# A change to a kernel

A Trainium2 kernel in raw Bass. Each change is traced through the code before it is run; then its result is given, and at the end why.

## The inputs

The reference program's inputs, by name, type and shape:

~~~text
L0_attn_x: float32 [2, 4096, 256]
L0_attn_pos_phases: float32 [4096, 256]
L0_attn_Wpv: float32 [256, 256]
L0_attn_bpv: float32 [256]
L0_attn_Wk: float32 [256, 256]
L0_attn_bk: float32 [256]
L0_attn_Wkv: float32 [256, 256]
L0_attn_bkv: float32 [256]
L0_attn_Wg1: float32 [512, 256]
L0_attn_bg1: float32 [256]
L0_attn_Wg2: float32 [256, 1]
L0_attn_bg2: float32 [1]
L0_attn_Wb1: float32 [256, 128]
L0_attn_bb1: float32 [128]
L0_attn_Wb2: float32 [128, 2]
L0_attn_bb2: float32 [2]
L0_attn_ln_g: float32 [256]
L0_attn_ln_b: float32 [256]
L0_attn_Wo: float32 [256, 256]
L0_attn_bo: float32 [256]
L0_ffn_Wq: float32 [256, 512]
L0_ffn_bq: float32 [512]
L0_ffn_K1: float32 [64, 32]
L0_ffn_K2: float32 [64, 32]
L0_ffn_W_up: float32 [16384, 256]
L0_ffn_W_down: float32 [16384, 256]
~~~

## The kernel

This version passes the check below. Parts that the changes do not touch are left out, as marked.

~~~python
from contextlib import ExitStack
from concourse import mybir
from concourse.alu_op_type import AluOpType as ALU
F32, F32R, F16, BF16, U16 = mybir.dt.float32, mybir.dt.float32r, mybir.dt.float16, mybir.dt.bfloat16, mybir.dt.uint16
ACT = mybir.ActivationFunctionType
AX = mybir.AxisListType
P = 128
D = 256
KD = D // P
HEADS = 8
NSQ = 64
TOPK = 10
LISTS = 2 * HEADS
SLOTS = HEADS * TOPK
NQ, NR = P, NSQ * NSQ // P
C = 256
NT = C // P
# ... lines 18 to 20 left out
BLK = C // BLOCKS
# ... lines 22 to 27 left out
NPAIR = 27
LAG = 3
WD_SLOTS = 4
AT_GATES = 1
POOL_PARTS = 13
WIDE = 3
# ... lines 34 to 36 left out
CA = 512
TA = CA // P
MAGIC = 12582912.0
TWO_PI = (6.28125, 0.0019350051879882812, 3.0199159819567534e-07)
PI = 3.1415925
def attention_phase(nc, ctx, sems, seqs, length, x_dram, x1_dram, w):
    sb = lambda name, shape, dt=F32: ctx.enter_context(nc.sbuf_tensor(name, shape, dt))
# ... lines 44 to 51 stand in the diff
    zeros = sb("a_zeros", [P, KD])
    wo = sb("a_wo", [P, KD, D])
    wg2 = sb("a_wg2", [P, KD])
    wb2 = sb("a_wb2", [P, 2])
    cols = sb("a_cols", [P, 7])
    head_b = sb("a_head_b", [P, 3])
# ... lines 58 to 62 left out
    ph = sb("a_ph", [P, TA * D])
    turns = sb("a_turns", [P, TA * D])
    cs = sb("a_cs", [P, 2, TA, 2, D])
    x = sb("a_x", [P, 4, TA, D])
    xn = sb("a_xn", [P, 4, TA, D])
    xT = sb("a_xT", [P, 4, 2, KD, CA + 1], F32R)
# ... lines 69 to 71 left out
    keysh = sb("a_keysh", [P, 2, TA, 2, D])
    key_end = sb("a_key_end", [1, seqs, 2, D])
    gh = sb("a_gh", [P, 3, CA])
    z = sb("a_z", [P, TA, 3])
    zmax = sb("a_zmax", [P, TA])
    den = sb("a_den", [P, 2, TA])
    gates = sb("a_gates", [P, 2, TA])
# ... lines 79 to 85 stand in the diff
    lnT = sb("a_lnT", [P, KD, CA])
    y = sb("a_y", [P, TA, D])
    stat = sb("a_stat", [P, 3, TA, 6])
    mv = sb("a_mv", [P, 3, TA, 2])
    rstd = sb("a_rstd", [P, 3, TA])
    tbank = [ps("a_ps_t0"), ps("a_ps_t1")]
    fbank = [ps("a_ps_f0"), ps("a_ps_f1")]
    pbank = [ps("a_ps_p0"), ps("a_ps_p1")]
    cbank = [ps("a_ps_c0"), ps("a_ps_c1")]
    flat = cs[0:3, :, :, :, :].rearrange("p a t s d -> p (a t s d)")
    brow, brest, bsum = (flat[:, i * 5 * D:(i + 1) * 5 * D] for i in range(3))
    bpart = prod[0:3, :, :, :, :].rearrange("p a b c d -> p (a b c d)")[:, 0:3 * 5 * D // 2].bitcast(BF16).rearrange(
# ... lines 98 to 103 left out
    weights_in = sem("a_weights_in")
    x_in = [sem(f"a_x_in{i}") for i in range(4)]
    ph_in = sem("a_ph_in")
    keysh_in = [sem(f"a_keysh_in{i}") for i in range(2)]
    key_end_in = [sem(f"a_key_end_in{i}") for i in range(seqs)]
    x1_out = sem("a_x1_out")
# ... lines 110 to 117 stand in the diff
    turns_done, reduce_done, clamp_done = (sem(f"a_{n}") for n in ("turns", "reduce", "clamp"))
    xT_lo_done, u_done, prod_done, blend_done = (sem(f"a_{n}") for n in ("xT_lo", "u", "prod", "blend"))
    z_done, zmax_done, zshift_done, den_done, recip_done, gate_done = (
        sem(f"a_{n}") for n in ("z", "zmax", "zshift", "den", "recip", "gate"))
# ... lines 122 to 141 stand in the diff
        def load(n):
            if n >= 4:
                sp.wait_ge(x1_done, n - 3)
            sp.dma_start(x[:, n % 4, :, :], rows_of(x_dram, where(n)[2])).then_inc(x_in[n % 4], 16)
        load(0)
        by_k = lambda a: a.rearrange("(k p) n -> p k n", p=P)
        for dst, src in ((ident[:, :], w["ident"]), (tri[:, :], w["tri"]), (last_row[:, :], w["last_row"]), (ones[:, :], w["ones"]),
                         (whole_proj[:, :, 0:D], by_k(w["wpv"])), (whole_proj[:, :, D:2 * D], by_k(w["wkv"])),
                         (whole_proj[:, :, 2 * D:3 * D], by_k(w["wk"])), (whole_g1, by_k(w["wg1"])), (whole_b1, by_k(w["wb1"])),
                         (wo[:, :, :], by_k(w["wo"])), (wg2[:, :], w["wg2"]), (wb2[:, :], w["wb2"]), (cols[:, :], w["cols"]),
# ... lines 152 to 163 stand in the diff
            sp.wait_ge(key_done, n + 1)
            if n >= 2:
                sp.wait_ge(u_done, (n - 1) * TA)
            for dst, src in ((keysh[1:113, slot, :, :, :], key[0:112, slot, :, :, :]),
                             (keysh[113:128, slot, :, :, :], key[112:127, slot, :, :, :]),
                             (keysh[0:1, slot, 1:TA, :, :], key[127:128, slot, 0:TA - 1, :, :])):
# ... lines 170 to 176 stand in the diff
            sp.wait_ge(x1_done, n + 1)
            sp.dma_start(rows_of(x1_dram, where(n)[2]), y[:, :, :]).then_inc(x1_out, 16)
        for n in range(-2, chunks + 1):
            if has(n + 2):
                if n + 2 > 0:
                    load(n + 2)
                load_phases(n + 2)
            if has(n + 1):
                shift_keys(n + 1)
            if has(n - 1):
                store(n - 1)
        sp.wait_ge(x1_out, 16 * chunks)
    def pool_program(pool):
# ... lines 190 to 199 stand in the diff
                pool.wait_ge(norm_done[i], n)
            G.tensor_scalar(rstd[:, i, :], mv[:, i, :, 1], EPS, None, ALU.add).then_inc(eps_done[i], 1)
            pool.wait_ge(eps_done[i], n + 1)
            pool.wait_ge(constants, 1)
            G.tensor_tensor(rstd[:, i, :], rstd[:, i, :], minus_half[:, :], ALU.pow).then_inc(rstd_done[i], 1)
        def gather_terms(n, t):
            g = n * TA + t
            i = g % 2
            pool.wait_ge(prod_done, g + 1)
            if g >= 2:
                pool.wait_ge(blend_done, g - 1)
            G.tensor_tensor(ret[:, i, :, :], prod[:, i, :, 0, :], prod[:, i, :, 1, :], ALU.add).then_inc(ret_done, 1)
# ... lines 212 to 217 stand in the diff
            G.tensor_tensor(zmax[:, :], zmax[:, :], minus_half[:, :], ALU.pow).then_inc(groot_done, 1)
        def add_input(n):
            pool.wait_ge(norm_done[2], n + 1)
# ... lines 221 to 234 stand in the diff
            if has(n):
                gather_terms(n, 3)
            if has(n + 1):
                gate_root(n + 1)
            if has(n - 1):
                add_input(n - 1)
    def pe_program(pe):
        def f_freed(use):
            n, i = divmod(use, 7)
            if i < 2:
                pe.wait_ge(tanh_done, 2 * n + i + 1)
            elif i < 5:
                pe.wait_ge(hidden_done, 3 * n + i - 1)
            elif i == 5:
                pe.wait_ge(z_done, n + 1)
            else:
                pe.wait_ge(gcum_done, n + 1)
# ... lines 252 to 256 left out
        def values(n, t):
            g = n * TA + t
            bank = pbank[g % 2]
            pe.wait_ge(xT_lo_done, 2 * n + 2)
            pe.wait_ge(w_low_done, 1)
            pe.wait_ge(bias_done, 8)
            pe.wait_ge(constants, 1)
            if g >= 2:
                pe.wait_ge(u_done, g - 1)
            T.matmul(bank[:, :], ones3[:, :], bsplit[:, 0:2 * D], start=True, stop=False)
            for k in range(KD):
                for i, (wp, xp) in enumerate(three(lambda p: wproj[:, p, k, 0:2 * D],
                                                   lambda p: xT[:, n % 4, p, k, 1 + t * P:1 + (t + 1) * P])):
                    mm = T.matmul(bank[:, :], xp, wp, start=False, stop=k == KD - 1 and i == 2)
            mm.then_inc(values_pe, 1)
        def turn_x(n):
            for k in range(KD):
                bank = tbank[1 - k]
                pe.wait_ge(norm_done[0], n + 1)
                pe.wait_ge(weights_in, 16 * N_WEIGHTS)
                if n >= 3:
                    pe.wait_ge(y_done, 2 * (n - 3) + k + 1)
                elif n >= 1:
                    pe.wait_ge(xT_lo_done, 2 * (n - 1) + k + 1)
                for t in range(TA):
# ... lines 282 to 301 stand in the diff
                bank = f_bank(n, half)
                pe.wait_ge(xT_lo_done, 2 * n + 2)
                pe.wait_ge(w_low_done, 1)
                pe.wait_ge(bias_done, 8)
                pe.wait_ge(constants, 1)
                T.matmul(bank[:, 0:D], ones3[:, :], bsplit[:, 2 * D:3 * D], start=True, stop=False, skip_group_check=True)
                T.matmul(bank[:, D:2 * D], ones3[:, :], bsplit[:, 2 * D:3 * D], start=False, stop=False, skip_group_check=True)
                for i in range(2):
                    t = 2 * half + i
                    for k in range(KD):
                        for part, (wp, xp) in enumerate(three(lambda p: wproj[:, p, k, 2 * D:3 * D],
                                                              lambda p: xT[:, n % 4, p, k, 1 + t * P:1 + (t + 1) * P])):
                            mm = T.matmul(bank[:, i * D:(i + 1) * D], xp, wp, start=False,
                                          stop=i == 1 and k == KD - 1 and part == 2, skip_group_check=True)
                mm.then_inc(keys_pe, 1)
        def gating(n):
            slot = n % 4
            for m in range(3):
                bank = f_bank(n, 2 + m)
                pe.wait_ge(before_done, n + 1)
                tok = lambda first, k: lambda p: xT[:, slot, p, k, first:first + CA]
# ... lines 323 to 329 left out
                for i, (a, c) in enumerate(parts):
                    mm = T.matmul(bank[:, :], a, c, start=i == 0, stop=i == len(parts) - 1)
                mm.then_inc(hidden_pe, 1)
        def turn_blend(n):
            for k in range(KD):
                bank = tbank[1 - k]
                pe.wait_ge(norm_done[1], n + 1)
                if n + 2 < chunks:
# ... lines 338 to 340 left out
                for t in range(TA):
                    mm = T.transpose(bank[:, t * P:(t + 1) * P], bl[:, n % 2, t, k * P:(k + 1) * P], ident[:, :])
                mm.then_inc(lnT_pe, 1)
        def logits(n):
            bank = f_bank(n, 5)
            pe.wait_ge(hidden_done, 3 * n + 3)
            for t in range(TA):
                tok = slice(t * P, (t + 1) * P)
                for m in range(2):
                    T.matmul(bank[:, 3 * t:3 * t + 1], gh[:, m, tok], wg2[:, m:m + 1], start=m == 0, stop=m == 1)
                mm = T.matmul(bank[:, 3 * t + 1:3 * t + 3], gh[:, 2, tok], wb2[:, :], start=True, stop=True)
            mm.then_inc(logits_pe, 1)
        def project_out(n):
            for half in range(2):
                bank = tbank[1 - half]
                pe.wait_ge(lnT_done, 2 * n + 2)
                pe.wait_ge(bias_done, 8)
                T.matmul(bank[:, :], ones3[:, :], bsplit[:, 3 * D:5 * D], start=True, stop=False, skip_group_check=True)
                for i in range(2):
                    t = 2 * half + i
                    for k in range(KD):
                        mm = T.matmul(bank[:, i * D:(i + 1) * D], lnT[:, k, t * P:(t + 1) * P], wo[:, k, :],
                                      start=False, stop=i == 1 and k == KD - 1, skip_group_check=True)
                mm.then_inc(wo_pe, 1)
        def gate_sums(n):
            j, b, _ = where(n)
# ... lines 367 to 380 stand in the diff
            if has(n):
                values(n, 0)
                values(n, 1)
            if has(n + 1):
                turn_x(n + 1)
            if has(n):
                sums(n, 0)
            if has(n + 1):
                keys(n + 1)
            if has(n):
                values(n, 2)
                sums(n, 1)
                values(n, 3)
# ... lines 394 to 397 left out
            if has(n + 1):
                logits(n + 1)
            if has(n):
                sums(n, 2)
            if has(n - 1):
                project_out(n - 1)
            if has(n):
                sums(n, 3)
            if has(n + 1):
                gate_sums(n + 1)
    def act_program(act):
        act.wait_ge(weights_in, 16 * N_WEIGHTS)
        for parts, whole in pairs:
            op = S.copy(parts[:, 0, :, :], whole)
        op.then_inc(w_high_done, 1)
        def turn_x(n):
            j, b, _ = where(n)
            slot = n % 4
            for k in range(KD):
                act.wait_ge(xT_pe, 2 * n + k + 1)
                if n >= 4:
                    act.wait_ge(values_pe, (n - 3) * TA)
                S.copy(xT[:, slot, 0, k, 1:CA + 1], tbank[1 - k][:, :]).then_inc(xT_hi_done, 1)
# ... lines 421 to 436 stand in the diff
                if n:
                    act.wait_ge(key_done, n)
                S.activation(th[:, 2 * half:2 * half + 2, :], fbank[(7 * n + half) % 2][:, :].rearrange("p (t d) -> p t d", t=2),
                             ACT.Tanh).then_inc(tanh_done, 1)
        def gating(n):
            for m in range(3):
                act.wait_ge(hidden_pe, 3 * n + m + 1)
                if n:
                    act.wait_ge(logits_pe, n)
                S.activation(gh[:, m, :], fbank[(7 * n + 2 + m) % 2][:, :], ACT.Gelu, bias=cols[:, m:m + 1]).then_inc(hidden_done, 1)
        def key_waves(n):
            slot = n % 2
            act.wait_ge(tanh_done, 2 * n + 2)
            S.activation(tha[:, :, :], th[:, :, :], ACT.Abs).then_inc(th_abs_done, 1)
            act.wait_ge(th_abs_done, n + 1)
            act.wait_ge(constants, 1)
            act.wait_ge(w_low_done, 1)
# ... lines 454 to 460 stand in the diff
            for k in range(KD):
                act.wait_ge(lnT_pe, 2 * n + k + 1)
                if n:
                    act.wait_ge(wo_pe, 2 * n)
                S.activation(lnT[:, k, :], tbank[1 - k][:, :], ACT.Identity, bias=cols[:, 5 + k:6 + k],
                             scale=cols[:, 3 + k:4 + k]).then_inc(lnT_done, 1)
        def gate_exp(n):
# ... lines 468 to 507 stand in the diff
        op.then_inc(w_low_done, 1)
        V.tensor_copy(bpart[:, 0, :], brow).then_inc(bias_done, 1)
        dve.wait_ge(bias_done, 1)
        V.tensor_tensor(brest, brow, bpart[:, 0, :], ALU.subtract).then_inc(bias_done, 1)
        dve.wait_ge(bias_done, 2)
        V.tensor_copy(bpart[:, 1, :], brest).then_inc(bias_done, 1)
        dve.wait_ge(bias_done, 3)
        V.tensor_tensor(brest, brest, bpart[:, 1, :], ALU.subtract).then_inc(bias_done, 1)
        dve.wait_ge(bias_done, 4)
        V.tensor_copy(bpart[:, 2, :], brest).then_inc(bias_done, 1)
        dve.wait_ge(bias_done, 5)
        V.tensor_scalar(bsum, bpart[:, 0, :], row_mask[:, 0:1], None, ALU.mult).then_inc(bias_done, 1)
        dve.wait_ge(bias_done, 6)
        V.scalar_tensor_tensor(bsum, bpart[:, 1, :], row_mask[:, 1:2], bsum, ALU.mult, ALU.add).then_inc(bias_done, 1)
        dve.wait_ge(bias_done, 7)
        V.scalar_tensor_tensor(bsplit[:, :], bpart[:, 2, :], row_mask[:, 2:3], bsum, ALU.mult, ALU.add).then_inc(bias_done, 1)
        def aggregate(i, n):
            dve.wait_ge(stats_done[i], n + 1)
            if n:
                dve.wait_ge(norm_done[i], n)
            for t in range(TA):
                op = V.bn_aggr(mv[:, i, t, :], stat[:, i, t, :])
            op.then_inc(aggr_done[i], 1)
# ... lines 531 to 559 stand in the diff
            g = n * TA + t
            dve.wait_ge(ret_pos_done, g + 1)
            if n >= 2:
                dve.wait_ge(norm_done[1], n - 1)
            V.scalar_tensor_tensor(bl[:, n % 2, t, :], ret[:, g % 2, 1, :], fac[:, n % 2, 1, t:t + 1], ret[:, g % 2, 0, :],
                                   ALU.mult, ALU.add).then_inc(blend_done, 1)
        def turn_x(n):
            for k in range(KD):
                dve.wait_ge(xT_hi_done, 2 * n + k + 1)
                V.tensor_tensor(xT[:, n % 4, 1, k, 1:CA + 1], tbank[1 - k][:, :],
                                xT[:, n % 4, 0, k, 1:CA + 1].bitcast(F32), ALU.subtract).then_inc(xT_lo_done, 1)
        def gate_factors(n):
            dve.wait_ge(groot_done, n + 1)
            V.scalar_tensor_tensor(z[:, :, 1:3], z[:, :, 1:3], 1.0 / 16, den[:, 1, :].unsqueeze(2).to_broadcast([P, TA, 2]),
                                   ALU.mult, ALU.mult).then_inc(zscale_done, 1)
# ... lines 575 to 578 left out
            V.tensor_tensor(fac[:, n % 2, 1, :], z[:, :, 2], zmax[:, :], ALU.mult).then_inc(fac_done, 1)
# ... lines 580 to 587 left out
        def moments_in(n):
            dve.wait_ge(x_in[n % 4], 16 * (n // 4 + 1))
            if n:
                dve.wait_ge(aggr_done[0], n)
            for t in range(TA):
                op = V.bn_stats(stat[:, 0, t, :], x[:, n % 4, t, :])
# ... lines 594 to 614 stand in the diff
            for t in range(TA):
                op = scaled(1, bl[:, n % 2, t, :], bl[:, n % 2, t, :], t)
            op.then_inc(norm_done[1], 1)
        def norm_in(n):
            dve.wait_ge(rstd_done[0], n + 1)
            if n >= 4:
# ... lines 621 to 624 left out
        def gate_values(n):
            bank = fbank[(7 * n + 5) % 2]
            dve.wait_ge(logits_pe, n + 1)
            if n:
                dve.wait_ge(fac_done, n)
            V.tensor_tensor(z[:, :, :], bank[:, 0:3 * TA].rearrange("p (t c) -> p t c", c=3),
                            head_b[:, :].unsqueeze(1).to_broadcast([P, TA, 3]), ALU.add).then_inc(z_done, 1)
# ... lines 632 to 634 left out
            V.tensor_scalar(z[:, :, 0], z[:, :, 0], -1.0, None, ALU.mult)
            V.tensor_tensor(z[:, :, 1:3], z[:, :, 1:3], zmax[:, :].unsqueeze(2).to_broadcast([P, TA, 2]),
                            ALU.subtract).then_inc(zshift_done, 1)
            dve.wait_ge(exp_done, n + 1)
# ... lines 639 to 643 left out
            if n >= 2:
                dve.wait_ge(u_done, (n - 1) * TA)
                dve.wait_ge(gcum_pe, n - 1)
            V.tensor_copy(gates[:, n % 2, :], den[:, 0, :]).then_inc(gate_done, 1)
        def project_out(n):
            for half in range(2):
                dve.wait_ge(wo_pe, 2 * n + half + 1)
# ... lines 651 to 661 left out
        def gate_sums(n):
            bank = fbank[(7 * n + 6) % 2]
            dve.wait_ge(gcum_pe, n + 1)
            V.tensor_copy(gcum[:, n % 4, :], bank[:, 0:TA]).then_inc(gcum_done, 1)
            dve.wait_ge(gcum_done, n + 1)
            V.tensor_scalar(zmax[:, :], gcum[:, n % 4, :], 1.0, None, ALU.max).then_inc(gmax_done, 1)
# ... lines 668 to 672 left out
        for n in range(-2, chunks + 1):
# ... lines 674 to 679 left out
                turn_x(n + 1)
            if has(n):
                gate_factors(n)
            if has(n - 1):
                blend_moments(n - 1)
            if has(n):
                back(n, 0)
            if has(n + 2):
                moments_in(n + 2)
                reduce_phases(n + 2)
            if has(n - 1):
                blend_norm(n - 1)
            if has(n):
                terms(n, 2)
            if has(n + 2):
                norm_in(n + 2)
            if has(n):
                back(n, 1)
# ... lines 698 to 719 left out
    return x1_out, 16 * chunks
def experts_phase(nc, ctx, sems, chunks, x1_dram, out_dram, w, x1_written):
    sb = lambda name, shape, dt: ctx.enter_context(nc.sbuf_tensor(name, shape, dt))
    ps = lambda name: ctx.enter_context(nc.psum_tensor(name, [P, 512], F32))
    sem = lambda name: sems.enter_context(nc.semaphore(name))
    T, V, S, G = nc.tensor, nc.vector, nc.scalar, nc.gpsimd
# ... lines 726 to 735 left out
    keys = sb("b_keys", [P, 256], F32)
    wup = sb("b_wup", [P, NR, D], F32)
    x1 = sb("b_x1", [P, NT, D], F32)
    x1t = sb("b_x1t", [P, NT, D], F32)
    xT = sb("b_xT", [P, KD, C], F32)
# ... lines 741 to 804 left out
    xT_done, xT_hi_done, q_done, score_done, exp_done, picked_done, gateT_done, ghi_done = (
        sem(f"b_{n}") for n in ("xT", "xT_hi", "q", "score", "exp", "picked", "gateT", "ghi"))
    gates_done, wd_hi_done, gelu_done, rid_done, minus_qid_done, distance_done, ohq_act_done = (
        sem(f"b_{n}") for n in ("gates", "wd_hi", "gelu", "rid", "minus_qid", "distance", "ohq_act"))
    xT_pe, q_pe, score_pe, picks_pe, picked_pe, gate_pe, gates_pe, down_pe, up_pe = (
        sem(f"b_{n}_pe") for n in ("xT", "q", "score", "picks", "picked", "gate", "gates", "down", "up"))
    N_CONSTS = 6
    has = lambda m: 0 <= m < chunks
# ... lines 813 to 815 left out
    for m in range(-3, chunks):
# ... lines 817 to 825 left out
    def twice(v):
        return v.unsqueeze(2).to_broadcast([SLOTS, C, 2])
    def whole_slot(n):
        return wd_split[n % WD_SLOTS][:, :, :, :, :].rearrange("p a k r q -> p (a k r q)").bitcast(F32)
    def sp_program(sp):
        for dst, src in ((ident, w["ident"]), (ident16, w["ident16"]), (pair_no, w["pair_no"]),
                         (keys, w["keys"]), (bq, w["bq"])):
            sp.dma_start(dst[:, :], src).then_inc(consts_in, 16)
        sp.dma_start(minus_q, w["minus_q"]).then_inc(consts_in, 16)
        sp.dma_start(wq[:, :, :], w["wq"].rearrange("(k p) n -> p k n", p=P)).then_inc(wq_in, 16)
        def load(m):
            if m:
                sp.wait_ge(xT_pe, m)
            sp.wait_ge(*x1_written)
            sp.dma_start(x1[:, :, :], x1_view[m]).then_inc(x1_in, 16)
        def load_wdown():
            sp.dma_start(wdown, w["wdown"].rearrange("(k p) r q -> p k r q", p=P)).then_inc(wdown_in, 16)
        def keep_parts(half):
            for p in range(half * PAIRS_R // 2, (half + 1) * PAIRS_R // 2):
                sp.wait_ge(wd_lo_done, p + 1)
                sp.dma_start(wd_dram[p], whole_slot(p)).then_inc(wd_out[p % WD_SLOTS], 16)
        def parts_kept():
            sp.dma_start(wup[:, :, :], w["wup"]).then_inc(wup_in, 16)
            for i in range(WD_SLOTS):
                sp.wait_ge(wd_out[i], 16 * len(range(i, PAIRS_R, WD_SLOTS)))
        def load_residual(m):
            if m:
                sp.wait_ge(res_done, m)
            else:
                sp.wait_ge(q_no_done, 1)
            sp.dma_start(x1t[:, :, :], x1_view[m]).then_inc(x1t_in, 16)
        def store(m):
            sp.wait_ge(res_done, m + 1)
            sp.dma_start(out_view[m], y[:, :, :]).then_inc(out_done, 16)
        def load_down(m, p):
            n = m * PAIRS_R + p
            if n >= WD_SLOTS:
                sp.wait_ge(down_pe, n - WD_SLOTS + 1)
            sp.dma_start(whole_slot(n), wd_dram[p]).then_inc(wd_in[n % WD_SLOTS], 16)
        load(0)
        load_wdown()
        for m in range(-3, chunks + 1):
# ... lines 868 to 880 left out
        sp.wait_ge(out_done, 16 * chunks)
    def pool_program(pool):
        G.memset(gelu_in[:, :], 0.0)
        G.memset(one[:, :], 1.0)
        G.memset(minus_half[:, :], -0.5).then_inc(half_set, 1)
        def low_x(m):
            pool.wait_ge(xT_hi_done, m + 1)
            G.tensor_tensor(xT_lo[:, m % 3, :, :], xT[:, :, :], xT_hi[:, m % 3, :, :].bitcast(F32),
                            ALU.subtract).then_inc(xT_lo_done, 1)
        def root(i, m):
# ... lines 891 to 893 left out
            G.tensor_scalar(rstd[:, i, :], mv[:, i, :, 1], EPS, None, ALU.add).then_inc(eps_done[i], 1)
            pool.wait_ge(eps_done[i], m + 1)
            pool.wait_ge(half_set, 1)
            G.tensor_tensor(rstd[:, i, :], rstd[:, i, :], minus_half[:, :], ALU.pow).then_inc(rstd_done[i], 1)
        def add_input(m):
            pool.wait_ge(x1t_in, 16 * (m + 1))
            pool.wait_ge(norm_done[1], m + 1)
            G.tensor_tensor(y[:, :, :], y[:, :, :], x1t[:, :, :], ALU.add).then_inc(res_done, 1)
        def low_down(p):
            slot = wd_split[p % WD_SLOTS]
            pool.wait_ge(wd_hi_done, p + 1)
            G.tensor_tensor(slot[:, 1, :, :, :], wdown[:, :, 2 * p:2 * p + 2, :], slot[:, 0, :, :, :].bitcast(F32),
                            ALU.subtract).then_inc(wd_lo_done, 1)
        def mix(m, p):
            pool.wait_ge(gelu_done, m * PAIRS_R + p + 1)
            pool.wait_ge(gates_done, GROUPS * (m + 1))
            G.tensor_tensor(hid[:, p % 4, :, :], hid[:, p % 4, :, :], gates[:, 2 * p:2 * p + 2, :], ALU.mult).then_inc(mix_done, 1)
        def norm_in(m):
            pool.wait_ge(rstd_done[0], m + 1)
            for t in range(NT):
                op = G.tensor_scalar(x1[:, t, :], x1[:, t, :], mv[:, 0, t, 0:1], rstd[:, 0, t:t + 1], ALU.subtract, ALU.mult)
            op.then_inc(norm_done[0], 1)
        def onehots(m, p):
            tok = slice(p * 5, min(p * 5 + 5, BLK))
# ... lines 918 to 921 left out
            G.tensor_tensor(ohq[:, tok, :].rearrange("p n (a b) -> p n a b", a=16),
                            oh16[:, tok, :].unsqueeze(3).to_broadcast(shape),
                            oh8[:, tok, :].unsqueeze(2).to_broadcast(shape), ALU.mult).then_inc(ohq_pool_done, 1)
        def low_gates(m):
# ... lines 926 to 928 left out
            G.tensor_tensor(glo[:, :, :], twice(gateT[:, :]), ghi[:, :, :], ALU.subtract).then_inc(glo_done, 1)
        def pair_numbers(m):
# ... lines 931 to 933 left out
            for a0, na, nb, off in PAIRS:
                for a in range(a0, a0 + na) if nb > 1 else ():
                    first = off + (a - a0) * nb
                    G.tensor_tensor(cid[:, :, first:first + nb, :], id1[:, :, a, :].unsqueeze(2).to_broadcast([P, HEADS, nb, NT]),
                                    id2[:, :, 0:nb, :], ALU.add)
            a0, na, nb, off = PAIRS[-1]
            G.tensor_tensor(cid[:, :, off:off + na, :], id1[:, :, a0:a0 + na, :],
                            id2[:, :, 0:1, :].to_broadcast([P, HEADS, na, NT]), ALU.add).then_inc(cid_done, 1)
        for m in range(-3, chunks + 1):
# ... lines 943 to 964 left out
    def pe_program(pe):
# ... lines 966 to 976 left out
        def gate_matrix(m, b):
# ... lines 978 to 984 left out
            for g in range(b * BLOCK_GROUPS, (b + 1) * BLOCK_GROUPS):
                bank = fill(("gates", m, g))
                for n in range(GROUP):
                    tok = g * GROUP + n
                    for part in range(2):
                        mm = T.matmul(bank[:, n * NR:(n + 1) * NR], ohq[:, tok, :], ohr[:, b % 2, tok - b * BLK, part, :],
                                      start=part == 0, stop=part == 1)
                mm.then_inc(gates_pe, 1)
        def turn_x(m):
# ... lines 994 to 999 left out
            for k in range(KD):
                for t in range(NT):
                    mm = T.transpose(mbank[0][:, k * C + t * P:k * C + (t + 1) * P], x1[:, t, k * P:(k + 1) * P], ident[:, :])
            mm.then_inc(xT_pe, 1)
        def sum_picks(m):
# ... lines 1005 to 1009 left out
            for c in range(0, NPAIR, WIDE):
                mm = T.matmul(rows, ident16[:, :], pk[:, :, c:c + WIDE, :], start=c == 0, stop=c == NPAIR - WIDE)
            mm.then_inc(picks_pe, 1)
        def turn_picks(m):
            pe.wait_ge(picked_done, m + 1)
            pe.wait_ge(xT_done, min(m + 2, chunks))
            for t in range(NT):
                for c in range(WIDE):
                    mm = T.matmul(mbank[0][0:SLOTS, t * P:(t + 1) * P], picked[:, :, c, t], ident16[:, :],
                                  start=c == 0, stop=c == WIDE - 1)
            mm.then_inc(picked_pe, 1)
        def turn_gates(m):
            pe.wait_ge(gate_done, m + 1)
            pe.wait_ge(picked_done, m + 1)
            for t in range(NT):
                mm = T.transpose(mbank[1][0:SLOTS, t * P:(t + 1) * P], gate[:, t, :], ident[:, :])
            mm.then_inc(gate_pe, 1)
        def queries(m):
            pe.wait_ge(xT_done, m + 1)
            pe.wait_ge(wq_in, 16)
            for half in range(2):
                bank = fill(("q", m, half))
                for j in range(2):
                    for k in range(KD):
                        n = 2 * half + j
                        mm = T.matmul(bank[:, j * C:(j + 1) * C], wq[:, k, n * P:(n + 1) * P], xT[:, k, :],
                                      start=k == 0, stop=k == KD - 1)
                mm.then_inc(q_pe, 1)
        def scores(m):
            for half in range(2):
                pe.wait_ge(q_done, 2 * m + half + 1)
                for t in range(NT):
                    bank = fill(("score", m, 2 * half + t))
                    for j in range(2):
                        mm = T.matmul(bank[:, j * 256:(j + 1) * 256], qT[:, 2 * half + j, t * P:(t + 1) * P], keys[:, :],
                                      start=True, stop=True)
                    mm.then_inc(score_pe, 1)
        def down(m, p):
# ... lines 1048 to 1053 left out
            for j in range(2):
                parts = [(wd[:, w_part, k, j, :], x_part[:, m % 3, k, :]) for k in range(KD)
                         for w_part, x_part in ((0, xT_hi), (0, xT_lo), (1, xT_hi))]
                for i, (a, c) in enumerate(parts):
                    mm = T.matmul(hbank[p % 2][:, j * C:(j + 1) * C], a, c, start=i == 0, stop=i == len(parts) - 1)
            mm.then_inc(down_pe, 1)
        def up(m, p):
# ... lines 1061 to 1065 left out
            for j in range(2):
                for t in range(NT):
                    mm = T.matmul(abank[:, t * D:(t + 1) * D], hid[:, p % 4, j, t * P:(t + 1) * P], wup[:, 2 * p + j, :],
                                  start=p == 0 and j == 0 and t == 0, stop=p == PAIRS_R - 1 and j == 1 and t == NT - 1,
                                  skip_group_check=True)
            mm.then_inc(up_pe, 1)
        for m in range(-3, chunks + 1):
# ... lines 1073 to 1092 left out
    def act_program(act):
        def keep_gates(m, b):
# ... lines 1095 to 1098 left out
            for g in range(b * BLOCK_GROUPS, (b + 1) * BLOCK_GROUPS):
                act.wait_ge(gates_pe, GROUPS * m + g + 1)
                S.mul(gates[:, :, g * GROUP:(g + 1) * GROUP],
                      sbank[fills["gates", m, g] % 3][:, :].rearrange("p (n r) -> p r n", r=NR),
                      1.0 / GATE_SCALE).then_inc(gates_done, 1)
        def turn_x(m):
            act.wait_ge(xT_pe, m + 1)
# ... lines 1106 to 1108 left out
            S.copy(xT[:, :, :], mbank[0][:, :].rearrange("p (k c) -> p k c", k=KD)).then_inc(xT_done, 1)
# ... lines 1110 to 1112 left out
            S.copy(xT_hi[:, m % 3, :, :], xT[:, :, :]).then_inc(xT_hi_done, 1)
        def turn_picks(m):
# ... lines 1115 to 1117 left out
            S.copy(picked[:, :, :, :].rearrange("p s c t -> p (s c t)"),
                   mbank[1][:, 0:NT * WIDE * SLOTS]).then_inc(picked_done, 1)
        def turn_gates(m):
# ... lines 1121 to 1123 left out
            S.mul(gateT[:, :], mbank[1][0:SLOTS, 0:C], GATE_SCALE).then_inc(gateT_done, 1)
# ... lines 1125 to 1127 left out
            S.copy(ghi[:, :, :], gateT[:, :].unsqueeze(2).to_broadcast([SLOTS, C, 2])).then_inc(ghi_done, 1)
        def queries(m):
            for half in range(2):
# ... lines 1131 to 1136 left out
                bank = sbank[fills["q", m, half] % 3]
                for j in range(2):
                    n = 2 * half + j
                    op = S.activation(qT[:, n, :], bank[:, j * C:(j + 1) * C], ACT.Identity, bias=bq[:, n:n + 1])
                op.then_inc(q_done, 1)
        def scores(m):
            for half in range(2):
                for t in range(NT):
# ... lines 1145 to 1148 left out
                    S.copy(score[:, t, 8 * half:8 * half + 8, :].rearrange("p l n -> p (l n)"),
                           sbank[fills["score", m, 2 * half + t] % 3][:, :]).then_inc(score_done, 1)
        def soften(m):
            g4 = gate[:, :, :].rearrange("p t (h k) -> p (t h) k", k=TOPK)
            act.wait_ge(shift_done, m + 1)
            S.activation(g4, g4, ACT.Exp).then_inc(exp_done, 1)
            act.wait_ge(half_set, 1)
            S.activation(unused[:, :], gelu_in[:, :], ACT.Gelu)
# ... lines 1157 to 1222 left out
    def dve_program(dve):
# ... lines 1224 to 1306 left out
        def lists_first(m, t):
            src = lambda l: score[:, t, l, :]
# ... lines 1309 to 1321 left out
        def lists_rest(m, t):
            src = lambda l: score[:, t, l, :]
# ... lines 1324 to 1362 left out
        def pairs_top(m, t):
            src = lambda h: cand[:, t * HEADS + h, :]
# ... lines 1365 to 1464 left out
def build(nc, x, phases, wpv, wkv, wk, wg1, wg2, wb1, wb2, wo, cols, head_b, brow, row_mask, ident, tri, last_row, ones,
          ident16, wq, bq, keys, wdown, wup, pair_no, r_no, minus_q, out, seqs, length):
    x1 = nc.dram_tensor("x1_between", [seqs * length, D], F32, kind="Internal").ap()
# ... lines 1468 to 1478 left out
def kernel(**inputs):
# ... lines 1480 to 1484 left out
    seqs, length, width = x.shape
# ... lines 1486 to 1491 left out
    keys = np.zeros((P, 4 * NSQ), k1.dtype)
    for i, k in enumerate((k1, k2, k1, k2)):
        keys[i * half:(i + 1) * half, i * NSQ:(i + 1) * NSQ] = k.T
    last_row = np.zeros((P, P), x.dtype)
    last_row[-1] = 1
    arrays = dict(
# ... lines 1498 to 1504 left out
        last_row=last_row, ones=np.ones((P, P), x.dtype), ident16=np.eye(P, dtype=np.float16),
# ... lines 1506 to 1521 left out
~~~

## The check

Each version is built for the chip and then run in the instruction-level simulator with its race detector on. The run must end, and the outputs must be finite and agree with the reference within bounds. A version can fail by a data race, a semaphore race, a deadlock, NaN or inf, wrong values, a read of memory that it has not written, or a refusal by the build. The simulator fills memory that was never written with NaN and refuses most reads of bytes that still belong to an earlier tile.

## Change 1, to the kernel above

~~~diff
--- before.py
+++ after.py
@@ -44,8 +44,10 @@
     ps = lambda name: ctx.enter_context(nc.psum_tensor(name, [P, 512], F32))
     sem = lambda name: sems.enter_context(nc.semaphore(name))
     T, V, S, G = nc.tensor, nc.vector, nc.scalar, nc.gpsimd
-    chunks = seqs * length // CA
+    per_seq = length // CA
+    chunks = seqs * per_seq
     ident, tri, last_row, ones = (sb(f"a_{n}", [P, P]) for n in ("ident", "tri", "last_row", "ones"))
+    upto, rest = (sb(f"a_{n}", [P, P], F32R) for n in ("upto", "rest"))
     wproj = sb("a_wproj", [P, 2, KD, 3 * D], F32R)
     wg1 = sb("a_wg1", [P, 2, 2 * KD, D], F32R)
     wb1 = sb("a_wb1", [P, 2, KD, P], F32R)
@@ -79,7 +81,7 @@
     gcum = sb("a_gcum", [P, 4, TA])
     fac = sb("a_fac", [P, 2, 2, TA])
     u = sb("a_u", [P, 2, 4 * D])
-    carry = sb("a_carry", [P, seqs, 4 * D])
+    u_hi, u_lo = (sb(f"a_{n}", [P, 2, 4 * D], F32R) for n in ("u_hi", "u_lo"))
     prod = sb("a_prod", [P, 2, 2, 2, D])
     ret = sb("a_ret", [P, 2, 2, D])
     bl = sb("a_bl", [P, 2, TA, D])
@@ -110,8 +112,9 @@
     constants = sem("a_constants")
     eps_done = [sem(f"a_eps{i}") for i in range(3)]
     rstd_done = [sem(f"a_rstd{i}") for i in range(3)]
-    ret_done, ret_pos_done, groot_done, x1_done = (sem(f"a_{n}") for n in ("ret", "ret_pos", "groot", "x1"))
-    w_low_done, bias_done = sem("a_w_low"), sem("a_bias")
+    ret_done, ret_pos_done, groot_done, x1_done, u_lo_done = (
+        sem(f"a_{n}") for n in ("ret", "ret_pos", "groot", "x1", "u_lo"))
+    w_low_done, bias_done, upto_done = sem("a_w_low"), sem("a_bias"), sem("a_upto")
     stats_done = [sem(f"a_stats{i}") for i in range(3)]
     aggr_done = [sem(f"a_aggr{i}") for i in range(3)]
     norm_done = [sem(f"a_norm{i}") for i in range(3)]
@@ -122,20 +125,20 @@
     gcum_done, gmax_done, zscale_done, fac_done, y_done = (sem(f"a_{n}") for n in ("gcum", "gmax", "zscale", "fac", "y"))
     w_high_done, xT_hi_done, before_done, tanh_done, th_abs_done, key_done = (
         sem(f"a_{n}") for n in ("w_high", "xT_hi", "x_before", "tanh", "th_abs", "key"))
-    hidden_done, exp_done, carry_done, lnT_done, ph_abs_done, cs_done = (
-        sem(f"a_{n}") for n in ("hidden", "exp", "carry", "lnT", "ph_abs", "cs"))
-    xT_pe, keys_pe, hidden_pe, logits_pe, gcum_pe, values_pe, sums_pe, lnT_pe, wo_pe = (
-        sem(f"a_{n}_pe") for n in ("xT", "keys", "hidden", "logits", "gcum", "values", "sums", "lnT", "wo"))
+    hidden_done, exp_done, u_hi_done, lnT_done, ph_abs_done, cs_done = (
+        sem(f"a_{n}") for n in ("hidden", "exp", "u_hi", "lnT", "ph_abs", "cs"))
+    xT_pe, keys_pe, hidden_pe, logits_pe, gcum_pe, values_pe, rest_pe, sums_pe, lnT_pe, wo_pe = (
+        sem(f"a_{n}_pe") for n in ("xT", "keys", "hidden", "logits", "gcum", "values", "rest", "sums", "lnT", "wo"))
     N_WEIGHTS = 16
     has = lambda n: 0 <= n < chunks
     def where(n):
-        j, b = divmod(n, seqs)
+        b, j = divmod(n, per_seq)
         rows = slice(b * length + j * CA, b * length + (j + 1) * CA)
         return j, b, rows
     def rows_of(dram, rows):
         return dram[rows, :].rearrange("(t p) d -> p t d", p=P)
     def keysh_count(n):
-        return 16 * (3 + 4 * (n // seqs))
+        return 16 * 4 * (n // 2 + 1)
     def three(w_parts, x_parts):
         return [(w_parts(i), x_parts(j)) for i, j in ((0, 0), (0, 1), (1, 0))]
     def sp_program(sp):
@@ -152,12 +155,11 @@
                          (head_b[:, :], w["head_b"]), (brow, w["brow"]), (row_mask[:, :], w["row_mask"])):
             sp.dma_start(dst, src).then_inc(weights_in, 16)
         def load_phases(n):
-            j = n // seqs
-            if n % seqs == 0:
-                if j:
-                    sp.wait_ge(cs_done, j)
-                sp.dma_start(ph[:, :].rearrange("p (t d) -> p t d", t=TA),
-                             rows_of(w["phases"], slice(j * CA, (j + 1) * CA))).then_inc(ph_in, 16)
+            j = n % per_seq
+            if n:
+                sp.wait_ge(cs_done, n)
+            sp.dma_start(ph[:, :].rearrange("p (t d) -> p t d", t=TA),
+                         rows_of(w["phases"], slice(j * CA, (j + 1) * CA))).then_inc(ph_in, 16)
         def shift_keys(n):
             j, b, _ = where(n)
             slot = n % 2
@@ -170,7 +172,9 @@
                 sp.dma_start(dst, src).then_inc(keysh_in[slot], 16)
             if j:
                 sp.wait_ge(key_end_in[b], 16 * j)
-                sp.dma_start(keysh[0:1, slot, 0, :, :], key_end[0:1, b, :, :]).then_inc(keysh_in[slot], 16)
+            else:
+                sp.wait_ge(constants, 1)
+            sp.dma_start(keysh[0:1, slot, 0, :, :], key_end[0:1, b, :, :]).then_inc(keysh_in[slot], 16)
             sp.wait_ge(keysh_in[slot], keysh_count(n))
             sp.dma_start(key_end[0:1, b, :, :], key[127:128, slot, TA - 1, :, :]).then_inc(key_end_in[b], 16)
         def store(n):
@@ -190,10 +194,8 @@
         G.memset(minus_half[:, :], -0.5)
         G.memset(half_pi[:, :], PI / 2)
         G.memset(ones3[:, :], 1.0)
-        for b in range(seqs):
-            G.memset(keysh[0:1, b, 0, :, :], 0.0)
-        G.memset(zeros[:, :], 0.0)
-        G.memset(carry[:, :, :], 0.0).then_inc(constants, 1)
+        G.memset(key_end[:, :, :, :], 0.0)
+        G.memset(zeros[:, :], 0.0).then_inc(constants, 1)
         def root(i, n):
             pool.wait_ge(aggr_done[i], n + 1)
             if n:
@@ -212,6 +214,11 @@
             pool.wait_ge(ret_done, g + 1)
             pool.wait_ge(fac_done, n + 1)
             G.tensor_scalar(ret[:, i, 0, :], ret[:, i, 0, :], fac[:, n % 2, 0, t:t + 1], None, ALU.mult).then_inc(ret_pos_done, 1)
+        def low_terms(n, t):
+            g = n * TA + t
+            i = g % 2
+            pool.wait_ge(u_hi_done, g + 1)
+            G.tensor_tensor(u_lo[:, i, :], u[:, i, :], u_hi[:, i, :].bitcast(F32), ALU.subtract).then_inc(u_lo_done, 1)
         def gate_root(n):
             pool.wait_ge(gmax_done, n + 1)
             pool.wait_ge(constants, 1)
@@ -221,14 +228,19 @@
             pool.wait_ge(x_in[n % 4], 16 * (n // 4 + 1))
             G.tensor_tensor(y[:, :, :], y[:, :, :], x[:, n % 4, :, :], ALU.add).then_inc(x1_done, 1)
         for n in range(-2, chunks + 1):
+            if has(n):
+                low_terms(n, 0)
             if has(n - 1):
                 root(1, n - 1)
             if has(n):
+                low_terms(n, 1)
                 gather_terms(n, 0)
             if has(n + 2):
                 root(0, n + 2)
             if has(n):
+                low_terms(n, 2)
                 gather_terms(n, 1)
+                low_terms(n, 3)
                 gather_terms(n, 2)
             if has(n - 1):
                 root(2, n - 1)
@@ -282,20 +294,22 @@
                     mm = T.transpose(bank[:, t * P:(t + 1) * P], xn[:, n % 4, t, k * P:(k + 1) * P], ident[:, :])
                 mm.then_inc(xT_pe, 1)
         def sums(n, t):
-            j, b, _ = where(n)
             g = n * TA + t
-            i = g % 2
-            first = j == 0 and t == 0
-            pe.wait_ge(u_done, g + 1)
-            pe.wait_ge(weights_in, 16 * N_WEIGHTS)
-            pe.wait_ge(constants, 1)
+            first = g % (per_seq * TA) == 0
+            pe.wait_ge(upto_done, 1)
             if g:
                 pe.wait_ge(prod_done, g)
-            for h in range(2):
-                mm = T.matmul(cbank[h][:, :], tri[:, :], u[:, i, h * 512:(h + 1) * 512], start=True, stop=first)
             if not first:
                 for h in range(2):
-                    mm = T.matmul(cbank[h][:, :], last_row[:, :], carry[:, b, h * 512:(h + 1) * 512], start=False, stop=True)
+                    for part in (u_hi, u_lo):
+                        mm = T.matmul(cbank[h][:, :], rest[:, :], part[:, (g - 1) % 2, h * 512:(h + 1) * 512], start=False, stop=False,
+                                      skip_group_check=True)
+                mm.then_inc(rest_pe, 1)
+            pe.wait_ge(u_lo_done, g + 1)
+            for h in range(2):
+                for part in (u_hi, u_lo):
+                    mm = T.matmul(cbank[h][:, :], upto[:, :], part[:, g % 2, h * 512:(h + 1) * 512], start=first and part is u_hi,
+                                  stop=part is u_lo, skip_group_check=True)
             mm.then_inc(sums_pe, 1)
         def keys(n):
             for half in range(2):
@@ -367,14 +381,14 @@
             bank = f_bank(n, 6)
             pe.wait_ge(gate_done, n + 1)
             if j:
-                pe.wait_ge(gcum_done, n - seqs + 1)
+                pe.wait_ge(gcum_done, n)
             g = gates[:, n % 2, :]
             mm = T.matmul(bank[:, 0:TA], tri[:, :], g, start=True, stop=False)
             for t in range(TA - 1):
                 mm = T.matmul(bank[:, t + 1:TA], ones[:, :], g[:, t:t + 1].to_broadcast([P, TA - 1 - t]), start=False,
                               stop=not j and t == TA - 2)
             if j:
-                mm = T.matmul(bank[:, 0:TA], last_row[:, :], gcum[:, (n - seqs) % 4, TA - 1:TA].to_broadcast([P, TA]),
+                mm = T.matmul(bank[:, 0:TA], last_row[:, :], gcum[:, (n - 1) % 4, TA - 1:TA].to_broadcast([P, TA]),
                               start=False, stop=True)
             mm.then_inc(gcum_pe, 1)
         for n in range(-2, chunks + 1):
@@ -421,16 +435,19 @@
             act.wait_ge(xT_lo_done, 2 * n + 2)
             act.wait_ge(constants, 1)
             for part in range(2):
-                src = xT[:, (n - seqs) % 4, part, :, CA:CA + 1].bitcast(F32) if j else zeros[:, :].unsqueeze(2)
+                src = xT[:, (n - 1) % 4, part, :, CA:CA + 1].bitcast(F32) if j else zeros[:, :].unsqueeze(2)
                 op = S.copy(xT[:, slot, part, :, 0:1], src)
             op.then_inc(before_done, 1)
-        def keep_carry(n, t):
+        def high_terms(n, t):
             g = n * TA + t
-            b = n % seqs
-            act.wait_ge(sums_pe, g + 1)
-            for h in range(2):
-                op = S.copy(carry[96:128, b, h * 512:(h + 1) * 512], cbank[h][96:128, :])
-            op.then_inc(carry_done, 1)
+            act.wait_ge(u_done, g + 1)
+            if g >= 2:
+                seq_tiles = per_seq * TA
+                if (g - 1) % seq_tiles == 0:
+                    act.wait_ge(sums_pe, g - 1)
+                else:
+                    act.wait_ge(rest_pe, g - 1 - (g - 1) // seq_tiles)
+            S.copy(u_hi[:, g % 2, :], u[:, g % 2, :]).then_inc(u_hi_done, 1)
         def keys(n):
             for half in range(2):
                 act.wait_ge(keys_pe, 2 * n + half + 1)
@@ -454,7 +471,8 @@
             if n >= 2:
                 act.wait_ge(prod_done, (n - 1) * TA)
                 act.wait_ge(keysh_in[slot], keysh_count(n - 2))
-                act.wait_ge(key_end_in[slot], 16 * ((n - 2) // seqs + 1))
+                j, b, _ = where(n - 2)
+                act.wait_ge(key_end_in[b], 16 * (j + 1))
             S.activation(key[:, slot, :, 1, :], th[:, :, :], ACT.Sin, scale=PI)
             S.activation(key[:, slot, :, 0, :], tha[:, :, :], ACT.Sin, bias=half_pi[:, :], scale=-PI).then_inc(key_done, 1)
         def turn_blend(n):
@@ -468,40 +486,43 @@
             act.wait_ge(zshift_done, n + 1)
             S.activation(z[:, :, :], z[:, :, :], ACT.Exp).then_inc(exp_done, 1)
         def waves(n):
-            j, slot = n // seqs, n // seqs % 2
-            if n % seqs:
-                return
-            act.wait_ge(clamp_done, j + 1)
+            slot = n % 2
+            act.wait_ge(clamp_done, n + 1)
             S.activation(turns[:, :], ph[:, :], ACT.Abs).then_inc(ph_abs_done, 1)
             four = lambda a: a.rearrange("p (t d) -> p t d", t=TA)
-            act.wait_ge(ph_abs_done, j + 1)
+            act.wait_ge(ph_abs_done, n + 1)
             act.wait_ge(bias_done, 8)
-            if j >= 2:
-                act.wait_ge(prod_done, (j - 1) * seqs * TA)
+            if n >= 2:
+                act.wait_ge(prod_done, (n - 1) * TA)
             S.activation(cs[:, slot, :, 1, :], four(ph[:, :]), ACT.Sin)
             S.activation(cs[:, slot, :, 0, :], four(turns[:, :]), ACT.Sin, bias=half_pi[:, :], scale=-1.0).then_inc(cs_done, 1)
         for n in range(-2, chunks + 1):
+            if has(n):
+                high_terms(n, 0)
             if has(n + 1):
                 turn_x(n + 1)
             if has(n):
-                keep_carry(n, 0)
+                high_terms(n, 1)
             if has(n + 1):
                 keys(n + 1)
             if has(n):
-                keep_carry(n, 1)
+                high_terms(n, 2)
             if has(n + 1):
                 gating(n + 1)
-                key_waves(n + 1)
             if has(n - 1):
                 turn_blend(n - 1)
             if has(n + 1):
+                key_waves(n + 1)
+            if has(n):
+                high_terms(n, 3)
+            if has(n + 1):
                 gate_exp(n + 1)
-            if has(n):
-                keep_carry(n, 2)
-                keep_carry(n, 3)
             if has(n + 1):
                 waves(n + 1)
     def dve_program(dve):
+        dve.wait_ge(weights_in, 16 * N_WEIGHTS)
+        V.tensor_copy(upto[:, :], tri[:, :])
+        V.tensor_tensor(rest[:, :], ones[:, :], tri[:, :], ALU.subtract).then_inc(upto_done, 1)
         dve.wait_ge(w_high_done, 1)
         for parts, whole in pairs:
             op = V.tensor_tensor(parts[:, 1, :, :], whole, parts[:, 0, :, :].bitcast(F32), ALU.subtract)
@@ -531,29 +552,27 @@
         def scaled(i, dst, src, t):
             return V.tensor_scalar(dst, src, mv[:, i, t, 0:1], rstd[:, i, t:t + 1], ALU.subtract, ALU.mult)
         def terms(n, t):
-            j = n // seqs
             g = n * TA + t
             i = g % 2
             bank = pbank[i]
             twice = lambda v: v.unsqueeze(1).to_broadcast([P, 2, D])
             dve.wait_ge(values_pe, g + 1)
-            dve.wait_ge(cs_done, j + 1)
+            dve.wait_ge(cs_done, n + 1)
             dve.wait_ge(gate_done, n + 1)
             dve.wait_ge(keysh_in[n % 2], keysh_count(n))
             if g >= 2:
-                dve.wait_ge(sums_pe, g - 1)
-            V.tensor_tensor(u[:, i, 0:2 * D].rearrange("p (s d) -> p s d", s=2), cs[:, j % 2, t, :, :],
+                dve.wait_ge(u_lo_done, g - 1)
+            V.tensor_tensor(u[:, i, 0:2 * D].rearrange("p (s d) -> p s d", s=2), cs[:, n % 2, t, :, :],
                             twice(bank[:, 0:D]), ALU.mult)
             V.scalar_tensor_tensor(u[:, i, 2 * D:4 * D].rearrange("p (s d) -> p s d", s=2), twice(bank[:, D:2 * D]),
                                    gates[:, n % 2, t:t + 1], keysh[:, n % 2, t, :, :], ALU.mult, ALU.mult).then_inc(u_done, 1)
         def back(n, t):
-            j = n // seqs
             g = n * TA + t
             i = g % 2
-            dve.wait_ge(carry_done, g + 1)
+            dve.wait_ge(sums_pe, g + 1)
             if g >= 2:
                 dve.wait_ge(ret_done, g - 1)
-            V.tensor_tensor(prod[:, i, 0, :, :], cbank[0][:, :].rearrange("p (s d) -> p s d", s=2), cs[:, j % 2, t, :, :], ALU.mult)
+            V.tensor_tensor(prod[:, i, 0, :, :], cbank[0][:, :].rearrange("p (s d) -> p s d", s=2), cs[:, n % 2, t, :, :], ALU.mult)
             V.tensor_tensor(prod[:, i, 1, :, :], cbank[1][:, :].rearrange("p (s d) -> p s d", s=2),
                             key[:, n % 2, t, :, :], ALU.mult).then_inc(prod_done, 1)
         def blend(n, t):
@@ -594,21 +613,18 @@
             op.then_inc(stats_done[0], 1)
             aggregate(0, n)
         def reduce_phases(n):
-            j = n // seqs
-            if n % seqs:
-                return
-            dve.wait_ge(ph_in, 16 * (j + 1))
-            if j:
-                dve.wait_ge(cs_done, j)
+            dve.wait_ge(ph_in, 16 * (n + 1))
+            if n:
+                dve.wait_ge(cs_done, n)
             V.tensor_scalar(turns[:, :], ph[:, :], 0.15915494309189535, MAGIC, ALU.mult, ALU.add).then_inc(turns_done, 1)
-            dve.wait_ge(turns_done, 2 * j + 1)
+            dve.wait_ge(turns_done, 2 * n + 1)
             V.tensor_scalar(turns[:, :], turns[:, :], MAGIC, None, ALU.subtract).then_inc(turns_done, 1)
-            dve.wait_ge(turns_done, 2 * j + 2)
+            dve.wait_ge(turns_done, 2 * n + 2)
             for i, part in enumerate(TWO_PI):
                 if i:
-                    dve.wait_ge(reduce_done, 3 * j + i)
+                    dve.wait_ge(reduce_done, 3 * n + i)
                 V.scalar_tensor_tensor(ph[:, :], turns[:, :], -part, ph[:, :], ALU.mult, ALU.add).then_inc(reduce_done, 1)
-            dve.wait_ge(reduce_done, 3 * j + 3)
+            dve.wait_ge(reduce_done, 3 * n + 3)
             V.tensor_scalar(ph[:, :], ph[:, :], -PI, PI, ALU.max, ALU.min).then_inc(clamp_done, 1)
         def blend_norm(n):
             dve.wait_ge(rstd_done[1], n + 1)
~~~

### Trace

1. Hunks in order.
- Setup: `per_seq`, `chunks`; new SBUF `upto`, `rest` (F32R, 512 B per partition each).
- `carry` goes; `u_hi`, `u_lo` [P, 2, 4D] F32R arrive, 8 KiB each.
- Semaphores `u_lo_done`, `upto_done`, `u_hi_done`, `rest_pe`; `carry_done` goes.
- `where` becomes sequence-major; `keysh_count` becomes 64 per use of a slot.
- SP: `load_phases` runs for every chunk, waiting on `cs_done` n; `shift_keys` always copies `key_end`.
- Pool: `key_end` is zeroed instead of row 0 of `keysh`; `low_terms` is added at four places.
- PE: `sums` keeps a running sum in `cbank`; `gate_sums` takes its carry from chunk n-1.
- ACT: `xT` column 0 comes from n-1; `high_terms` replaces `keep_carry`; `key_waves` moves after `turn_blend`; `waves` runs per chunk.
- DVE: `upto`/`rest` are built first; `terms`, `back` and `reduce_phases` use n in place of j.

2. Running sum. Is the algebra right? `tri` as stationary operand gives, in row m, the sum over k<=m. After tile g-1 row m holds C + sum(k<=m). `rest = ones - tri` adds the k>m part, giving the full total in every row, and `upto` adds the new inclusive prefix. `start=first and part is u_hi` sets the start once per bank at a sequence's first tile. Later matmuls have start=False, so they add where the bits are set, as the Trainium skill's PSUM page states. Each `cbank[h]` is a bank of its own, so neither start clears the other. The values hold.

3. Reuse of `u_hi`. With st = per_seq*TA, tile g overwrites slot g%2, last read by the rest matmuls of tile g-1, or by the upto matmuls of g-2 when g-1 is first. After `sums` of g-1, `rest_pe` is (g-1) - (g-1)//st. The code waits for `g - 1 - (g - 1) // seq_tiles`, the same number: for g=2, rest_pe>=1 with st>=8. At g-1 = st it takes `sums_pe >= g-1`, which covers tile g-2. Both are exact.

4. Reuse of `u_lo` and `u`. Pool waits `u_hi_done >= g+1`, and ACT raised that only after its PE wait, so overwriting `u_lo[g%2]` is ordered. DVE rewrites `u` after `u_lo_done >= g-1`, which covers Pool's read of g-2 and, through `u_hi_done`, ACT's read. `cbank` reads by DVE are followed by `pe.wait_ge(prod_done, g)`. No race here.

5. Key shift. Each chunk now puts 3+1 copies on its slot, 64 per use, matching `16 * 4 * (n // 2 + 1)`. At j=0 SP waits `constants`, so `key_end` is zero before it is read. The write-back of `key_end` follows the full `keysh_in` count. `key_waves` waits `key_end_in[b]` at 16*(j+1) for chunk n-2, with b and j from `where`, which matches. Closed.

6. Operands. `upto`, `rest`, `u_hi`, `u_lo` are all F32R, written in that type by DVE, ACT or Pool. Pool touches only SBUF. `rest` and `upto` come from DVE after `weights_in`. Net SBUF growth is the new tiles less `carry`; the total cannot be formed because tiles are left out.

7. Phase pipeline. `cs_done` is raised once per `waves(n)`: `waves(0)` gives 1, `waves(1)` gives 2. `reduce_phases(n)` now has `if n: dve.wait_ge(cs_done, n)`, for every chunk. Before the change odd chunks returned when seqs is 2, and chunk 2 needed only `cs_done >= 1`. Who reaches what first now?
- DVE calls `reduce_phases(n + 2)` in iteration n, before `terms(n, 2)`.
- ACT calls `waves(n + 1)` as the last item of iteration n.
So DVE in iteration n needs `cs_done >= n+2`, which only the end of ACT's iteration n supplies. What does ACT need from DVE before then?

8. Iteration n=-1 by hand. DVE: `turn_x(0)`, `moments_in(1)`, `reduce_phases(1)` waits `cs_done >= 1`. That needs ACT's `waves(0)`. ACT in iteration -1: `turn_x(0)`, `keys(0)`, `gating(0)`, `key_waves(0)`, then `gate_exp(0)`, which waits `zshift_done >= 1`. That increment stands in DVE's `gate_values(0)`. Its call is in an omitted part, but it waits `logits_pe >= 1`; PE's logits need `hidden_done >= 3`, the gating matmuls need `before_done`, and ACT raises that after `xT_lo_done >= 2` from DVE's `turn_x(0)`. So `gate_values(0)` can only follow `turn_x(0)` on DVE. The printed calls from there to `back(n, 1)` do not contain it, so it lies behind `reduce_phases(1)`. DVE waits for ACT's `waves(0)`, ACT for DVE's `gate_values(0)`: a cycle, given at least two chunks.

9. Iteration n=0 as a second check. DVE's `reduce_phases(2)` waits `cs_done >= 2`, from `waves(1)`. ACT comes to `high_terms(0, 2)` first, waiting `u_done >= 3`; the third increment is `terms(0, 2)`, which stands after `reduce_phases(2)` on DVE. This cycle needs three chunks and no omitted call beyond `terms(0, 0)` and `terms(0, 1)`. Could SP or another engine break it? SP's `load_phases(2)` also waits `cs_done >= 2` before raising `ph_in`, so it joins the cycle. Nothing else raises `cs_done`.

10. Other orders. Pool's `low_terms(n, 0)` first and `low_terms(n, 1)` after `root(1, n-1)` depend on `high_terms` and `blend_moments(n-1)`, both reachable. `turn_x` in ACT copies column CA of n-1, slot (n-1)%4, written one iteration earlier. `gate_sums` waits `gcum_done >= n`, raised in the prior iteration. These add no cycle.

11. Weighing. Running sum, slot reuse, key shift and operands hold. The phase pipeline does not: the per-chunk `cs_done` wait asks for a `waves` that ACT issues only after DVE work queued behind that very wait. It holds on every schedule and is met in iteration -1, before any output is stored. The forecast is a hang.

Verdict before the run: it deadlocks (chance of passing: 4 in 100).

### Result

The version deadlocked.

~~~text
DeadlockException: Deadlock detected!
simulate(): machine quiescent with 23 timeline(s) still parked — deadlock:
  Core 0: DVE waits for SP, SP waits for ACT, ACT waits for DVE.
  Core 0: DVE is stuck at I-4722 (EventSemaphore, just before kernel.py:619): a_ph_in (Sem105) is 16 and must be >= 32. SP I-8094 (DMACopy, kernel.py:161) would add 16, but SP is stuck at it; 14 more instructions would add to it.
  Core 0: SP is stuck at I-8094 (DMACopy, kernel.py:161): a_cs (Sem164) is 0 and must be >= 1. ACT I-3719 (Activation, kernel.py:498) would add 1, but comes 5 instructions after I-3713, where ACT is stuck; 15 more instructions would add to it.
  Core 0: ACT is stuck at I-3713 (Activation, kernel.py:487): a_zshift (Sem144) is 0 and must be >= 1. DVE I-4745 (TensorTensor, kernel.py:652) would add 1, but comes 14 instructions after I-4722, where DVE is stuck; 15 more instructions would add to i
~~~

## Trying a fix

Steps 8 and 9 found it: `a_cs` is 0 and must be >= 1, ACT stops on `a_zshift`, and SP's load keeps DVE at `a_ph_in` 16 instead of 32. Load and reduction must trail `waves` by one iteration; moving both calls adds no ACT wait.

~~~diff
--- before.py
+++ after.py
@@ -185,6 +185,6 @@
                 if n + 2 > 0:
                     load(n + 2)
-                load_phases(n + 2)
-            if has(n + 1):
+            if has(n + 1):
+                load_phases(n + 1)
                 shift_keys(n + 1)
             if has(n - 1):
@@ -703,5 +703,6 @@
             if has(n + 2):
                 moments_in(n + 2)
-                reduce_phases(n + 2)
+            if has(n + 1):
+                reduce_phases(n + 1)
             if has(n - 1):
                 blend_norm(n - 1)
~~~

In iteration n both calls now need `cs_done >= n + 1`, raised by `waves(n)` at the end of ACT's previous iteration, while `waves(n + 1)` gets its clamp from the current one. Each chunk is still loaded and reduced once, in order, so every count stands and no space is added. The remaining risk is a fault in the running sum or the tile order that the early hang hid; a pass is likely. Chance of passing: 88 in 100.

The patched version passed the check.

The pass confirms that moving both phase calls cures the hang; it does not test either hunk alone, and the patched version was not run on a chip. The patch gives up one iteration of lead for phase loading and reduction. "Load and reduction must trail `waves`" is too strong: ACT calling `waves(n + 2)` under `has(n + 2)` would also raise `cs_done` early enough for the old calls. That was not run. It would wait for `prod_done` at `(n + 1) * TA`, which `back(n, 3)` raises, and the place of that call is left out, so the printed lines do not settle whether it would run.

## Why change 1 failed

The rule comes from the code: each engine's program waits in order, and a count whose only producer sits behind the waiter never arrives. Before the change both phase functions worked once per `seqs` chunks, so with two sequences, as in step 7, every second call returned at once. The debugging page of the Trainium skill lists unsatisfiable semaphore waits as a cause of hangs, so a chip would hang too (not run).

The trace in hindsight. Step 8 decided it. It went straight to the `cs_done` wait inside `reduce_phases(1)`; DVE in fact parks one wait earlier, on `ph_in`, with SP as the link that step 9 named for chunk 2. Step 8 rested on the omitted call of `gate_values`, placed by the contiguous printed calls after `turn_x(n + 1)`; the message confirms the placement.

Step 9's second cycle, `terms(0, 2)` behind `reduce_phases(2)`, is absent from the patched version, where that call is `reduce_phases(1)`. Its pass also agrees with steps 2 to 6 in the simulator.

To carry over. When work done once per group of chunks becomes work for every chunk, recompute how far ahead each engine calls it. Check that the increment its buffer-reuse wait needs is issued before anything that depends on work queued behind that wait.
